# A change to a kernel

A Trainium2 kernel in raw Bass. Each change is traced through the code before it is run; then its result is given, and at the end why.

## The inputs

The reference program's inputs, by name, type and shape:

~~~text
x: float32 [6250, 256]
src: int32 [100000]
dst: int32 [100000]
edge_attr_16: float32 [100000, 16]
edge_attr_4: float32 [100000, 4]
L0_gnn_W_n: float32 [256, 256]
L0_gnn_attn_l: float32 [8, 32, 4]
L0_gnn_attn_r: float32 [8, 32, 4]
L0_gnn_attn_m: float32 [8, 16, 4]
L1_gnn_pW0: float32 [256, 256]
L1_gnn_pb0: float32 [256]
L1_gnn_lW0: float32 [256, 256]
L1_gnn_lb0: float32 [256]
L1_gnn_rW0: float32 [256, 256]
L1_gnn_pW1: float32 [256, 256]
L1_gnn_pb1: float32 [256]
L1_gnn_lW1: float32 [256, 256]
L1_gnn_lb1: float32 [256]
L1_gnn_rW1: float32 [256, 256]
L1_gnn_pW2: float32 [256, 256]
L1_gnn_pb2: float32 [256]
L1_gnn_lW2: float32 [256, 256]
L1_gnn_lb2: float32 [256]
L1_gnn_rW2: float32 [256, 256]
L1_gnn_ln_w: float32 [256]
L1_gnn_ln_b: float32 [256]
~~~

## The kernel

This version passes the check below. Parts that the changes do not touch are left out, as marked.

~~~python
import numpy as np
import concourse.bass as bass
from concourse import mybir
from contextlib import ExitStack
from itertools import count
fp32 = mybir.dt.float32
int32 = mybir.dt.int32
uint8 = mybir.dt.uint8
ALU = mybir.AluOpType
ACT = mybir.ActivationFunctionType
AX = mybir.AxisListType
P = 128
# ... lines 13 to 15 left out
BLOCKS = -(-N // P)
# ... lines 17 to 25 left out
TABLE = BLOCKS * P + P
# ... lines 27 to 36 left out
PASS_COLS = [512, 512, 512, 512]
PASSES = len(PASS_COLS)
PASS_AT = [sum(PASS_COLS[:part]) for part in range(PASSES)]
DENSE, HALF = sum(PASS_COLS), max(PASS_COLS)
DENSE_BLOCKS = DENSE // P
PITCH = N * P // E
LANES, LANE, DEPTH = 4, 32, 2
WIDTH = LANES * DEPTH
MARGIN = 40
# ... lines 46 to 48 left out
FIRST_TILE = (DENSE - MARGIN) // PITCH
WORK = -(-(LAST_TILE - FIRST_TILE - BEGUN) // WIDTH) + 1
BEGUN_PAIRS = BEGUN // DEPTH
OWN = FIRST_TILE + -(-(DENSE - PITCH * FIRST_TILE + MARGIN) // (DEPTH * PITCH)) * DEPTH
TURNED = 3 * P
PLACES = CHUNKS * TILES
PLACE_OFF = -FIRST_TILE % DEPTH
# ... lines 56 to 59 left out
assert PITCH * E == N * P and PITCH * FIRST_TILE + MARGIN <= DENSE and FIRST_TILE + PAIRED <= PLACES
# ... lines 61 to 70 left out
SPAN = OWN + 2 * RUN
SWEEP = OWN + RUN
NOWHERE = float(1 << 24)
# ... lines 74 to 86 left out
ROOT_SEED = float(0x5f3759df)
NEWTON = 7
PHASE_NUMBERS = count()
class Mem:
    pass
class Count:
    def __init__(self, sem, buffers):
        self.sem, self.buffers = sem, buffers
    def done(self, n):
        return self.buffers + n + 1
    def free(self, n):
        return n + 1
def phase(nc, name, **sems):
    stack = ExitStack()
    made = Mem()
    made.of = {}
    name = f"{name}{next(PHASE_NUMBERS)}"
    for key, buffers in sems.items():
        sem = nc.alloc_semaphore(f"{name}_{key}")
        made.of[key] = sem if buffers is None else Count(sem, buffers)
        if buffers:
            nc.gpsimd.sem_inc(sem, buffers)
    handles = [c.sem if isinstance(c, Count) else c for c in made.of.values()]
    def clear():
        nc.clear_and_free_semaphores(handles)
        nc.all_engine_barrier()
    stack.callback(clear)
    nc.all_engine_barrier()
    return stack, stack.enter_context(nc.Block()), made.of
def hold(eng, sem, value):
    eng.wait_ge(sem, value)
    eng.nop(nofuse=True)
def group_rows(ap):
    return ap.rearrange("(g j p) d -> g p j d", p=P, j=GROUP)
def prepare(nc, m, a):
    stack, block, s = phase(nc, "prepare", zeroed=0, iota=0, dv=0, weights=None, left_in=None, right_in=None, edge_weights=None, indices=None, others=None, pairs=None,
                            x0=None, x1=None, x2=None, x3=None, x4=None, x5=None, x6=None, put0=None, put1=None,
                            tr_w=0, wt_done=0, fold=0, folded=0, stats=0, mv=0, sqrt=0, rstd=0, shift=0, h=0, trans=0, ht=0,
                            mm=0, evac=0, sides=0, blank=0, conv=0, flag=0, flag_far=0, odd=0,
                            no_run=0, key=0, key_t=0, facts=0, key_rows=0, fact_put=None)
    x_g = group_rows(a["x"])
    index_loads = 11
    def pair_cols(q):
        return min(2, BLOCKS - 2 * q) * D
    def product(n):
        return m.ps[:, 4 + n % 4, :]
    def rows_free(eng, n):
        g = n // GROUP
        if n % GROUP == 0 and g >= 2:
            eng.wait_ge(s[f"put{g % 2}"], 32 * (g // 2))
    with stack:
        @block.gpsimd
        def _(pool):
            nc.gpsimd.iota(m.step[:], [[-1, P]], base=0, channel_multiplier=1,
                           allow_small_or_imprecise_dtypes=True)
            nc.gpsimd.iota(m.iota_p[:], [[0, 1]], base=0, channel_multiplier=1,
                           allow_small_or_imprecise_dtypes=True).then_inc(s["iota"].sem, 1)
            pool.wait_ge(s["zeroed"].sem, 1)
            for h in range(HEADS):
                pool.dma_start(m.attn_diag[h % 4 * HD:(h % 4 + 1) * HD, h // 4, HEADS * KINDS + h * KINDS:HEADS * KINDS + (h + 1) * KINDS],
                               a["L0_gnn_attn_r"][h]).then_inc(s["right_in"], 16)
            blanks = m.node_rows.rearrange("p k j c -> p (k j) c")[:, :, 0:WIDE].rearrange("p r (h c) -> p r h c", c=HW)
            nc.gpsimd.memset(blanks[:, :, :, HD], 0.0).then_inc(s["blank"].sem, 1)
            def load_list(out, in_):
                pool.dma_start(out, in_).then_inc(s["indices"], 16)
            edge_dst = a["dst_edges"].rearrange("c e -> (c e)")
            pool.dma_start(m.pair_dram.rearrange("(n o) -> n o", o=1),
                           bass.AP(tensor=edge_dst.tensor, offset=edge_dst.offset + FIRST_TILE * P, ap=[[DEPTH * P, PAIRS], [1, 1]]),
                           allow_slow_non_contiguous=True).then_inc(s["pairs"], 16)
            pool.wait_ge(s["no_run"].sem, 1)
            load_list(m.first[:, 1:CHUNKS], a["chunk_first"][:, 1:CHUNKS])
            load_list(m.first_all[:, 1:CHUNKS], a["chunk_first"][:, 1:CHUNKS].to_broadcast([P, CHUNKS - 1]))
            load_list(m.dst, a["dst"])
            load_list(m.lin_a, a["dst_line"])
            load_list(m.lin_b, a["dst_line_before"])
            load_list(m.last_all, a["chunk_last"].to_broadcast([P, CHUNKS]))
            load_list(m.floor_all, a["chunk_floor"].to_broadcast([P, CHUNKS]))
            load_list(m.lin_c[0:P - 1], edge_dst[RUN:RUN + (P - 1) * LINE].rearrange("(q j) -> q j", j=LINE))
            load_list(m.lin_c[P - 1:P, 0:REAL - RUN], edge_dst[(P - 1) * LINE + RUN:E].rearrange("(o j) -> o j", o=1))
            load_list(m.src[:], a["src"])
            nc.gpsimd.iota(m.iota_row[:], [[1, VIEW]], base=0, channel_multiplier=0,
                           allow_small_or_imprecise_dtypes=True)
            nc.gpsimd.iota(m.lane_at[:, 0:1], [[0, 1]], base=-window_base(0), channel_multiplier=1,
                           allow_small_or_imprecise_dtypes=True)
            nc.gpsimd.iota(m.lane_at[:, 1:WORK], [[-WIDTH * PITCH, WORK - 1]], base=-window_base(1), channel_multiplier=1,
                           allow_small_or_imprecise_dtypes=True)
            nc.gpsimd.iota(m.base_all, [[DEPTH * PITCH, PLACE_GROUPS], [0, DEPTH]],
                           base=PITCH * FIRST_TILE - MARGIN - (FIRST_TILE + PLACE_OFF) * PITCH, channel_multiplier=0,
                           allow_small_or_imprecise_dtypes=True).then_inc(s["iota"].sem, 1)
            pool.wait_ge(s["pairs"], 16)
            load_list(m.pair_first, m.pair_dram[None, :].to_broadcast([P, PAIRS]))
            for t in range(TILES):
                pool.dma_start(m.attn_edge[t * FEATS:(t + 1) * FEATS, t, :].rearrange("f (h n) -> f h n", n=KINDS),
                               a["L0_gnn_attn_m"].rearrange("h f t -> f h t")).then_inc(s["edge_weights"], 16)
            pool.wait_ge(s["dv"].sem, 1)
            pool.dma_start(m.right_dram[BLOCKS * P:TABLE], m.zeros).then_inc(s["fact_put"], 16)
            pool.dma_start(m.flag_dram[0:RUN].rearrange("(o n) -> o n", o=1), m.far_flags[0:1, 0:RUN]).then_inc(s["fact_put"], 16)
            pool.dma_start(m.flag_dram[RUN + CHUNKS * CHUNK:].rearrange("(o n) -> o n", o=1),
                           m.far_flags[0:1, 0:RUN + 1]).then_inc(s["fact_put"], 16)
            pool.dma_start(m.keys_dram[0:RUN].rearrange("(o e) -> o e", o=1), m.no_key[0:1]).then_inc(s["fact_put"], 16)
            pool.dma_start(m.keys_dram[RUN + P * OWN:].rearrange("(o e) -> o e", o=1), m.no_key[0:1]).then_inc(s["fact_put"], 16)
            pool.wait_ge(s["conv"].sem, 5)
            pool.dma_start(m.at_dram, m.pair).then_inc(s["fact_put"], 16)
            pool.wait_ge(s["flag_far"].sem, 1)
            pool.dma_start(m.flag_dram[RUN:RUN + CHUNKS * CHUNK].rearrange("(p n) -> p n", p=P), m.lin_f).then_inc(s["fact_put"], 16)
            pool.wait_ge(s["key_rows"].sem, 1)
            pool.dma_start(m.keys_dram[RUN:RUN + P * P].rearrange("(t e) -> t e", e=P), m.key_rows).then_inc(s["fact_put"], 16)
            pool.dma_start(m.keys_dram[RUN + P * P:RUN + 2 * P * P].rearrange("(t e) -> t e", e=P), m.key_rest).then_inc(s["fact_put"], 16)
            pool.dma_start(m.keys_dram[RUN + 2 * P * P:RUN + P * OWN].rearrange("(t e) -> t e", e=P),
                           m.key_tail[0:OWN - 2 * P]).then_inc(s["fact_put"], 16)
            pool.wait_ge(s["edge_weights"], 16 * TILES)
            pool.wait_ge(s["fact_put"], 16 * 10)
        @block.sync
        def _(sp):
            def load(out, in_):
                sp.dma_start(out, in_).then_inc(s["others"], 16)
            def load_rows(g):
                rows = x_g[g:g + 1].rearrange("o p j d -> (o p) j d")
                sp.dma_start(m.root[:, g * GROUP:(g + 1) * GROUP, :], rows).then_inc(s[f"x{g}"], 16)
            def load_layer(l):
                for half, w in ((0, f"L1_gnn_pW{l}"), (1, f"L1_gnn_rW{l}")):
                    load(m.w_pr[:, l, :, half * D:(half + 1) * D], a[w].rearrange("(k p) n -> p k n", p=P))
                for half, w in ((0, f"L1_gnn_pb{l}"), (1, f"L1_gnn_lb{l}")):
                    load(m.bias[:, l, half * D:(half + 1) * D], a[w][None, :].to_broadcast([P, D]))
                load(m.w_l[:, l], a[f"L1_gnn_lW{l}"].rearrange("(k p) n -> p k n", p=P))
            def store(g, first, end):
                at = g * GROUP
                sp.wait_ge(s["evac"].sem, s["evac"].done(at + end - 1))
                sp.wait_ge(s["sides"].sem, s["sides"].done(at + end - 1))
                for out, cols in ((m.table0, slice(0, ROW)), (m.right_dram, slice(ROW, ROW + 32))):
                    rows = out[(at + first) * P:(at + end) * P].rearrange("(j p) d -> p j d", p=P)
                    sp.dma_start(rows, m.node_rows[:, g % 2, first:end, cols]).then_inc(s[f"put{g % 2}"], 16)
            load_rows(0)
            sp.dma_start(m.w_node[:, :, 0:D], a["L0_gnn_W_n"].rearrange("(k p) n -> p k n", p=P)).then_inc(s["weights"], 16)
            for g in range(1, GROUPS):
                load_rows(g)
            for g in range(GROUPS - 1):
                store(g, 0, GROUP)
                if g < LAYERS:
                    load_layer(g)
            load(m.ln_w[:], a["L1_gnn_ln_w"][None, :].to_broadcast([P, D]))
            load(m.ln_b[:], a["L1_gnn_ln_b"][None, :].to_broadcast([P, D]))
            store(GROUPS - 1, 0, 4)
            store(GROUPS - 1, 4, GROUP)
            sp.wait_ge(s["others"], 16 * (5 * LAYERS + 2))
            sp.wait_ge(s["put0"], 32 * ((GROUPS + 1) // 2) + 32)
            sp.wait_ge(s["put1"], 32 * (GROUPS // 2))
        @block.scalar
        def _(act):
            act.wait_ge(s["zeroed"].sem, 1)
            for h in range(HEADS):
                act.dma_start(m.attn_diag[h % 4 * HD:(h % 4 + 1) * HD, h // 4, h * KINDS:(h + 1) * KINDS],
                              a["L0_gnn_attn_l"][h]).then_inc(s["left_in"], 16)
            def root_of(g):
                act.wait_ge(s["mv"].sem, s["mv"].done((g + 1) * GROUP - 1))
                if not g:
                    act.wait_ge(s["dv"].sem, 1)
                nc.scalar.activation(m.std[:, g, :], m.mv[:, g, :, 1], ACT.Sqrt, bias=m.eps_ln[:, 0:1]).then_inc(s["sqrt"].sem, 1)
# ... lines 245 to 275 left out
        def _(dve):
# ... lines 277 to 298 left out
            def windows(piece):
                conv = s["conv"].sem
                if piece == 0:
                    dve.wait_ge(s["indices"], 16 * index_loads)
                    dve.wait_ge(s["iota"].sem, 2)
                    nc.vector.tensor_copy(m.first_f, m.first_all)
                    nc.vector.memset(m.shift_by[:], 0.0).then_inc(conv, 1)
                elif piece == 1:
                    dve.wait_ge(conv, 1)
                    nc.vector.tensor_scalar(m.window_p[:], m.first_f, m.iota_p[:, 0:1], None, ALU.add)
# ... lines 309 to 322 left out
                elif piece == 5:
                    dve.wait_ge(conv, 5)
                    nc.vector.scalar_tensor_tensor(m.odd_at, m.place, float(DEPTH * PITCH + 2 * MARGIN), m.odd_low, ALU.is_ge, ALU.add)
                    nc.vector.tensor_scalar(m.odd_pair, m.pair, float(LANE), None, ALU.is_ge)
                elif piece == 6:
                    for j in range(LANES):
                        rows = slice(j * LANE, (j + 1) * LANE)
                        for some, pairs in ((m.lane_at[rows, 0:1], slice(j, min(j + 1, BEGUN_PAIRS))),
                                            (m.lane_at[rows, 1:WORK], slice(BEGUN_PAIRS + j, PAIRS, LANES))):
                            if pairs.start < pairs.stop:
                                nc.vector.scalar_tensor_tensor(some, m.pair_first[rows, pairs], float(-j * LANE), some, ALU.add, ALU.add)
            def run_facts(piece):
# ... lines 335 to 340 left out
                elif piece == 2:
                    dve.wait_ge(s["conv"].sem, 2)
                    nc.vector.tensor_scalar(m.odd_gap, m.shift_by[:], float(P), None, ALU.is_gt)
# ... lines 344 to 347 left out
                elif piece == 4:
                    nc.vector.tensor_scalar(m.odd_span, m.first_all, float(P), None, ALU.add).then_inc(odd, 1)
# ... lines 350 to 354 left out
            def key_facts(piece):
                key = s["key"].sem
                if piece == 0:
                    nc.vector.tensor_scalar(m.key_far, m.dst[:, 0:OWN], float(DENSE), NOWHERE, ALU.is_ge, ALU.mult)
                    nc.vector.scalar_tensor_tensor(m.key, m.src[:, 0:OWN], float(DENSE), m.dst[:, 0:OWN],
# ... lines 360 to 366 left out
                elif piece == 3:
                    nc.vector.tensor_copy(m.key_rest, m.ps[:, 3, P:2 * P])
                    nc.vector.tensor_copy(m.key_tail[0:OWN - 2 * P], m.ps[0:OWN - 2 * P, 3, 3 * P:4 * P])
# ... lines 370 to 377 left out
            dve.wait_ge(s["iota"].sem, 1)
# ... lines 379 to 397 left out
            scale_of(1)
            for n in range(BLOCKS):
                if n % GROUP == GROUP - 1 and n // GROUP + 2 < GROUPS:
                    scale_of(n // GROUP + 2)
                evacuate(n)
                fresh = [k for k in ([n + 17] if n > 2 else [2 * GROUP + 2 * n, 2 * GROUP + 2 * n + 1]) if k < BLOCKS]
                for k in fresh:
                    statistics(k)
                for k in fresh:
                    moments(k)
                if n >= LISTS_FROM and n % 2 == 0:
                    i = (n - LISTS_FROM) // 2
                    if i < 7:
                        windows(i)
                    elif i < 13:
                        run_facts(i - 7)
                    elif i < 17:
                        key_facts(i - 13)
            dve.wait_ge(s["facts"].sem, 1)
            dve.wait_ge(s["key_rows"].sem, 1)
        @block.tensor
        def _(pe):
            def turn(q):
                if q >= 3:
                    pe.wait_ge(s["ht"].sem, s["ht"].done(q - 3))
                for n in range(2 * q, min(2 * q + 2, BLOCKS)):
                    pe.wait_ge(s["h"].sem, s["h"].done(n))
                    for k in range(2):
                        at = (n % 2 * 2 + k) * P
                        last = nc.tensor.transpose(m.ps[:, q % 3, at:at + P], m.root[:, n, k * P:(k + 1) * P], m.ident[:])
                last.then_inc(s["trans"].sem, 1)
            def multiply(n):
                q, at = divmod(n, 2)
                pe.wait_ge(s["ht"].sem, s["ht"].done(q))
                if not n:
                    pe.wait_ge(s["folded"].sem, 1)
                if n >= 4:
                    pe.wait_ge(s["sides"].sem, s["sides"].done(n - 4))
                for k in range(2):
                    last = nc.tensor.matmul(product(n)[:, 0:D + 64], m.node_hT[:, q % 3, at * D + k * P:at * D + (k + 1) * P],
                                            m.w_node[:, k, :],
                                            start=(k == 0), stop=(k == 1))
                last.then_inc(s["mm"].sem, 1)
            pe.wait_ge(s["weights"], 16)
            pe.wait_ge(s["dv"].sem, 2)
            for k in range(2):
                for j in range(2):
                    last = nc.tensor.transpose(m.ps[:, 4 + j, k * P:(k + 1) * P],
                                               m.w_node[:, k, j * P:(j + 1) * P], m.ident[:])
            last.then_inc(s["tr_w"].sem, 1)
            pe.wait_ge(s["wt_done"].sem, 1)
            pe.wait_ge(s["left_in"], 16 * HEADS)
            pe.wait_ge(s["right_in"], 16 * HEADS)
            for k in range(2):
                for j in range(2):
                    last = nc.tensor.matmul(m.ps[:, 6 + k, 0:2 * HEADS * KINDS], m.w_nodeT[:, j, k * P:(k + 1) * P],
                                            m.attn_diag[:, j, :], start=(j == 0), stop=(j == 1))
            last.then_inc(s["fold"].sem, 1)
            for q in range(2):
                turn(q)
            for n in range(BLOCKS):
                if n % 2 == 0 and n + 4 < BLOCKS:
                    turn(n // 2 + 2)
                multiply(n)
                if n == LISTS_FROM + 30:
                    pe.wait_ge(s["odd"].sem, 3)
                    nc.tensor.matmul(m.ps[0:1, 3, 2 * P:2 * P + 1], m.odd[:], m.ones[:], start=True, stop=True)
                    pe.wait_ge(s["key"].sem, 2)
                    nc.tensor.transpose(m.ps[:, 3, P:2 * P], m.key[:, P:2 * P], m.ident[:])
                    nc.tensor.transpose(m.ps[0:OWN - 2 * P, 3, 3 * P:4 * P], m.key[:, 2 * P:OWN], m.ident[:])
                    nc.tensor.transpose(m.ps[:, 3, 0:P], m.key[:, 0:P], m.ident[:]).then_inc(s["key_t"].sem, 1)
def gather_chunk(pool, m, s, c, k, cols, table):
    for t in range(TILES):
        at = c * TILES + t
# ... lines 472 to 481 stand in the diff
        return bass.AP(tensor=view.tensor, offset=view.offset + offset, ap=[list(rows)] + steps)
    r, kind = divmod(piece, 3)
    counted, before = s["counted"].sem, 5 * r - 2 if r else 0
    if kind == 0:
        if r:
            dve.wait_ge(counted, before)
        else:
            dve.wait_ge(s["keys"], 16)
        nc.vector.tensor_tensor(m.same.rearrange("p (s i) -> p s i", s=RUN_PART),
                                m.keys[:, None, 0:SWEEP].to_broadcast([P, RUN_PART, SWEEP]),
                                moved(m.keys[:], RUN_PART * r + 1, [[1, RUN_PART], [1, SWEEP]]), ALU.is_equal).then_inc(counted, 1)
        return
    first = before + 1 + (2 if r else 1) * (kind - 1)
    total, view = ((m.later, moved(m.same, RUN, [[1, OWN], [SWEEP, RUN_PART]])),
                   (m.earlier, moved(m.same, RUN - 1 - RUN_PART * r, [[1, OWN], [SWEEP - 1, RUN_PART]])))[kind - 1]
    dve.wait_ge(counted, first)
    nc.vector.tensor_reduce(m.some if r else total, view, AX.X, ALU.add).then_inc(counted, 1)
    if r:
        dve.wait_ge(counted, first + 1)
        nc.vector.tensor_tensor(total, total, m.some, ALU.add).then_inc(counted, 1)
COUNTED = 5 * RUN_PARTS - 2
def place_cells(nc, dve, m, s):
# ... lines 504 to 512 stand in the diff
def there(n):
    return not isinstance(n, int) or 0 <= n < BLOCKS
def blocks_alone(eng, first, second):
    for n in range(-1, 2):
        first(n)
        second(n)
    with eng.Fori(2, BLOCKS - 1) as n:
        first(n)
        second(n)
    for n in range(BLOCKS - 1, BLOCKS + 2):
        first(n)
        second(n)
def block_rows(ap, n):
    return ap[bass.ds(n * P, P)]
def of_block(tile, n):
    return tile[:, bass.ds(n, 1), :].rearrange("p o c -> p (o c)")
def transpose_block(nc, m, bank, rows):
    for k in range(2):
        last = nc.tensor.transpose(m.ps[:, bank, k * P:(k + 1) * P], rows[:, k * P:(k + 1) * P], m.ident[:])
    return last
def project_transposed(nc, act, m, s, n):
    act.wait_ge(s["htrans"].sem, s["htrans"].done(n))
    act.wait_ge(s["proj"].sem, s["proj"].free(n))
    nc.scalar.activation(m.b_hT[:], m.ps[:, 4, 0:D], ACT.Copy).then_inc(s["ht"].sem, 1)
def project_relu(nc, act, m, s, n):
    act.wait_ge(s["evac"].sem, s["evac"].done(n))
    nc.scalar.activation(m.b_msg[:], m.b_msg[:], ACT.Relu).then_inc(s["relu"].sem, 1)
def project_transpose(nc, pe, m, s, n):
    pe.wait_ge(s["h"].sem, s["h"].done(n))
    pe.wait_ge(s["ht"].sem, s["ht"].free(n))
    transpose_block(nc, m, 4, m.b_h).then_inc(s["htrans"].sem, 1)
def project_multiply(nc, pe, m, s, l, n):
    pe.wait_ge(s["ht"].sem, s["ht"].done(n))
    pe.wait_ge(s["evac"].sem, s["evac"].free(n))
    for k in range(2):
        last = nc.tensor.matmul(m.ps[:, 5, :], m.b_hT[:, k * P:(k + 1) * P], m.w_pr[:, l, k, :], start=(k == 0), stop=(k == 1))
    last.then_inc(s["proj"].sem, 1)
def project_bias(nc, dve, m, s, l, n):
    dve.wait_ge(s["proj"].sem, s["proj"].done(n))
    dve.wait_ge(s["put_free"].sem, s["put_free"].free(n))
    nc.vector.tensor_tensor(m.b_msg[:], m.ps[:, 5, 0:D], m.bias[:, l, 0:D], ALU.add)
    nc.vector.tensor_tensor(of_block(m.root, n), m.ps[:, 5, D:2 * D], m.bias[:, l, D:2 * D], ALU.add).then_inc(s["evac"].sem, 1)
def project_store(sp, m, s, table, n):
    sp.wait_ge(s["relu"].sem, s["relu"].done(n))
    sp.dma_start(block_rows(table, n), m.b_msg[:]).then_inc(s["put"], 16)
def project_stored(sp, s, n):
    hold(sp, s["put"], 16 * n + 16)
    sp.sem_inc(s["put_free"].sem, 1)
def norm_statistics(nc, dve, m, s, rows, n):
    nc.vector.bn_stats(m.b_bn[:], rows).then_inc(s["stats"].sem, 1)
    hold(dve, s["stats"].sem, s["stats"].done(n))
    nc.vector.bn_aggr(m.b_mv[:], m.b_bn[:]).then_inc(s["mv"].sem, 1)
def norm_scale(nc, dve, m, s, n):
    dve.wait_ge(s["std"].sem, s["std"].done(n))
    nc.vector.reciprocal(m.b_rstd[:], m.b_std[:]).then_inc(s["rstd"].sem, 1)
    dve.wait_ge(s["rstd"].sem, s["rstd"].done(n))
    nc.vector.scalar_tensor_tensor(m.b_shift[:], m.b_mv[:, 0:1], -1.0, m.b_rstd[:], ALU.mult, ALU.mult).then_inc(s["shift"].sem, 1)
def norm_sqrt(nc, act, m, s, n):
    act.wait_ge(s["mv"].sem, s["mv"].done(n))
    nc.scalar.activation(m.b_std[:], m.b_mv[:, 1:2], ACT.Sqrt, bias=m.eps_ln[:, 0:1]).then_inc(s["std"].sem, 1)
def norm_apply(nc, act, m, s, rows, func, n):
    act.wait_ge(s["shift"].sem, s["shift"].done(n))
    act.wait_ge(s["h_free"].sem, s["h_free"].free(n))
    nc.scalar.activation(m.b_h[:], rows, func, bias=m.b_shift[:, 0:1], scale=m.b_rstd[:, 0:1]).then_inc(s["h"].sem, 1)
NORM_SEMS = dict(stats=0, mv=0, std=0, rstd=0, shift=0)
def newton_steps(n):
    return [n * NEWTON + i + 1 for i in range(NEWTON)]
def inverse_sqrt(nc, dve, m, s, n):
    newton, at = s["newton"].sem, newton_steps(n)
    y, half, cube = m.b_inv_norm[:], m.b_half[:], m.b_cube[:]
    nc.vector.tensor_scalar(half, m.b_norm2[:], -0.5, None, ALU.mult)
    nc.vector.tensor_scalar(y.bitcast(int32), m.b_norm2[:].bitcast(int32), 1, None, ALU.logical_shift_right).then_inc(newton, 1)
    dve.wait_ge(newton, at[0])
    nc.vector.tensor_scalar(y.bitcast(int32), y.bitcast(int32), -1.0, ROOT_SEED, ALU.mult, ALU.add).then_inc(newton, 1)
# ... lines 587 to 592 left out
class AttentionNodes:
# ... lines 594 to 624 left out
    def vector(nc, dve, m, s):
# ... lines 626 to 628 left out
        def second(n):
# ... lines 630 to 638 left out
            nc.vector.reciprocal(m.inv_deg[:, bass.ds(n, 1)], m.b_degree[:])
# ... lines 640 to 663 left out
class LayerNodes:
# ... lines 665 to 708 left out
    def vector(self, nc, dve, m, s):
# ... lines 710 to 712 left out
        def second(n):
            if there(n):
                dve.wait_ge(s["lmm"].sem, s["lmm"].done(n))
                nc.vector.scalar_tensor_tensor(m.b_o[:], m.ps[:, 2, 0:D], m.inv_deg[:, bass.ds(n, 1)], of_block(m.root, n),
# ... lines 717 to 789 left out
def cols_done(d):
    part, some = divmod(d, BLOCKS)
    return PASS_AT[part] * BLOCKS + some * PASS_COLS[part] if part < PASSES else DENSE * BLOCKS
def steps_done(q):
    early = cols_done(DENSE_EARLY)
    cols = min(DENSE * BLOCKS, early + (DENSE * BLOCKS - early) * (q + 1) // DENSE_LAST)
# ... lines 796 to 849 left out
def layers(nc, m, a):
# ... lines 851 to 868 left out
    with stack:
        @block.gpsimd
        def _(pool):
            for w in sweeps:
                table_done(pool, w.l)
                for v in range(w.chunk0 * DEPTH, (w.chunk0 + WORK) * DEPTH):
# ... lines 875 to 877 left out
                    for j, t in enumerate(quad_tiles(v)):
                        pool.indirect_dma_start(m.quad_ring[:, k, j, :], None, m.tables[w.l],
                                                bass.IndirectOffsetOnAxis(ap=m.src[:, t:t + 1], axis=0)).then_inc(s[f"rows{k}"], 16)
        @block.sync
        def _(sp):
            def bunch(g):
# ... lines 884 to 889 left out
                sp.dma_start(m.a_small[:, g % BUNCHES],
                             m.adj[j * P:(j + BUNCH) * P, PASS_AT[part]:PASS_AT[part] + HALF].rearrange("(j p) d -> p j d", p=P)
# ... lines 892 to 1045 left out
        def _(dve):
# ... lines 1047 to 1059 left out
            def merge(w, q):
                u, base = w.chunk0 + q, window_base(q)
                again = 2 * MARGIN if q else 0
                fresh = min(window_cols(q), BLOCKS * P - base) - again
# ... lines 1064 to 1067 left out
                leaving = (base + again + fresh - 1) // P - TURNED // P
# ... lines 1069 to 1073 left out
                for start, cols, add in [(*x, True) for x in ring_pieces(base, again)] + [(*x, False) for x in ring_pieces(base + again, fresh)]:
# ... lines 1075 to 1100 left out
            def finish(w, i):
# ... lines 1102 to 1108 left out
                nc.vector.tensor_scalar(m.b_degree[:], m.b_degree[:], float(D), NORM_EPS * NORM_EPS, ALU.mult, ALU.max).then_inc(s["length"].sem, 1)
# ... lines 1110 to 1216 left out
def attention(nc, m, a):
    stack, block, s = phase(nc, "attend", rows0=None, rows1=None, rows2=None, rows3=None, rows4=None, rows5=None, rows6=None,
# ... lines 1219 to 1224 left out
                            keys=None, zeros=0, zeroed=None, counted=0, built=None)
# ... lines 1226 to 1236 left out
    def at_step(c, later):
        n = slot_at.get(c - later)
# ... lines 1239 to 1248 left out
    with stack:
        @block.gpsimd
        def _(pool):
            placed = 0
            for c in range(CHUNKS):
# ... lines 1254 to 1256 left out
                if c >= BUILD_FROM:
                    if not placed:
                        pool.wait_ge(s["counted"].sem, COUNTED + 2)
                        pool.wait_ge(s["zeroed"], 16 * ZERO_STORES)
                    last = (OWN - LATE_CELLS) * (c + 1 - BUILD_FROM) // (CHUNKS - BUILD_FROM)
                    place_edges(pool, m, s, range(placed, last))
                    placed = last
            place_edges(pool, m, s, range(placed, OWN))
            pool.wait_ge(s["built"], 16 * OWN)
        @block.sync
        def _(sp):
            def load(c):
# ... lines 1269 to 1275 left out
                sp.dma_start(m.right[:, k, :], m.right_dram[bass.ds(first, P)]).then_inc(sem, 16)
                sp.dma_start(m.e_featT[:, k, :], featT[c:c + 1].rearrange("o f e -> (o f) e")).then_inc(sem, 16)
                sp.dma_start(m.e_mask[:, k, :], mask[c:c + 1].rearrange("o p n -> (o p) n")).then_inc(sem, 16)
                sp.dma_start(m.flags[:, k, :], bass.AP(tensor=m.flag_dram.tensor, offset=m.flag_dram.offset + c * CHUNK,
# ... lines 1280 to 1285 left out
            def window_out(c):
# ... lines 1287 to 1290 left out
                sp.dma_start(m.sums[bass.ds(at, P)], m.sums_out[:, c % 2, :]).then_inc(s[f"store{c % 2}"], 16)
# ... lines 1292 to 1307 left out
            sp.dma_start(m.keys[:], bass.AP(tensor=m.keys_dram.tensor, offset=m.keys_dram.offset,
                                            ap=[[OWN, P], [1, SPAN]])).then_inc(s["keys"], 16)
# ... lines 1310 to 1313 left out
            for c in range(steps):
# ... lines 1315 to 1320 left out
                if ZERO_FROM <= c < ZERO_FROM + ZERO_STORES:
                    if c == ZERO_FROM:
                        sp.wait_ge(s["zeros"].sem, 1)
                    pieces = BLOCKS * DENSE // (4 * ZEROS * ZERO_STORES)
                    first = (c - ZERO_FROM) * pieces * 4 * ZEROS
                    sp.dma_start(m.adj.rearrange("(p r) d -> p (r d)", p=P)[:, first:first + pieces * 4 * ZEROS].rearrange("p (k n) -> p k n", k=pieces),
# ... lines 1327 to 1606 left out
def any_tile(nc, m, a, name, cols, table, into, attend):
# ... lines 1608 to 1611 left out
    with stack:
        @block.sync
        def _(sp):
            with sp.Fori(0, tiles) as t:
                sp.wait_ge(s["edges_free"].sem, s["edges_free"].free(t))
                sp.dma_start(m.g_dst_bc, m.dst_tiles[bass.ds(t, 1)].to_broadcast([P, P])).then_inc(s["edges"], 16)
                sp.dma_start(m.g_featT, a["feat_tiles"][bass.ds(t, 1)].rearrange("o f e -> (o f) e")).then_inc(s["edges"], 16)
                sp.dma_start(m.g_mask, a["mask_tiles"][bass.ds(t, 1)].rearrange("o p n -> (o p) n")).then_inc(s["edges"], 16)
        @block.gpsimd
        def _(pool):
            with pool.Fori(0, tiles) as t:
                hold(pool, s["uniq"].sem, s["uniq"].done(t))
                pool.indirect_dma_start(m.g_rows[:, 0:cols], None, table,
                                        bass.IndirectOffsetOnAxis(ap=m.g_src, axis=0)).then_inc(s["got"], 16)
                if attend == "max":
                    pool.indirect_dma_start(m.g_right, None, m.right_dram,
                                            bass.IndirectOffsetOnAxis(ap=m.g_dst, axis=0)).then_inc(s["got"], 16)
                if attend == "sum":
                    pool.indirect_dma_start(m.g_max, None, m.max_dram,
                                            bass.IndirectOffsetOnAxis(ap=m.g_dst, axis=0)).then_inc(s["got"], 16)
                width = HEADS if attend == "max" else SUMC if weigh else D
                pool.indirect_dma_start(m.g_old[:, 0:width], None, into,
                                        bass.IndirectOffsetOnAxis(ap=m.g_dst, axis=0)).then_inc(s["got"], 16)
                hold(pool, s["merged"].sem, s["merged"].done(t))
                pool.indirect_dma_start(into, bass.IndirectOffsetOnAxis(ap=m.g_once, axis=0), m.g_old[:, 0:width], None,
                                        bounds_check=TABLE - 1, oob_is_err=False).then_inc(s["put"], 16)
# ... lines 1638 to 1660 left out
        def _(dve):
            with dve.Fori(0, tiles) as t:
# ... lines 1663 to 1669 left out
                nc.vector.tensor_copy(m.g_src, m.src[:, bass.ds(t, 1)])
                link(nc.vector.tensor_copy(m.g_dst, m.dst_all[:, bass.ds(t, 1)]))
# ... lines 1672 to 1675 left out
                link(nc.vector.tensor_scalar(m.g_dups, m.g_dups, float(TABLE), None, ALU.mult))
                link(nc.vector.tensor_tensor(m.g_dups, m.g_dups, m.g_dstf, ALU.add))
                nc.vector.tensor_copy(m.g_once, m.g_dups).then_inc(s["uniq"].sem, 1)
                gets = 32 if attend is None else 48
                dve.wait_ge(s["got"], gets * t + gets)
                if attend == "max":
                    dve.wait_ge(s["scores"].sem, s["scores"].done(t))
                    kinds = m.g_kinds
                    link(nc.vector.tensor_tensor(kinds, m.ps[:, 0, 0:32], m.g_rows[:, WIDE:ROW], ALU.add))
                    link(nc.vector.tensor_tensor(kinds, kinds, m.g_right, ALU.add))
                    kinds3 = kinds.rearrange("p (h n) -> p h n", n=KINDS)
                    link(nc.vector.tensor_tensor(kinds3, kinds3, m.g_mask[:, None, :].to_broadcast([P, HEADS, KINDS]), ALU.mult))
                    link(nc.vector.tensor_reduce(m.g_score0, kinds3, AX.X, ALU.add))
                    nc.vector.scalar_tensor_tensor(m.g_score, m.g_score0, SLOPE, m.g_score0, ALU.mult, ALU.max).then_inc(s["ready"].sem, 1)
                    dve.wait_ge(s["ready"].sem, s["ready"].done(t))
                    nc.vector.tensor_copy(m.g_scores[:, bass.ds(t, 1), :].rearrange("p o h -> p (o h)"), m.g_score)
                    dve.wait_ge(s["sT"].sem, s["sT"].done(t))
                    nc.vector.tensor_copy(m.g_scoreT, m.ps[0:HEADS, 1, 0:P]).then_inc(s["sTc"].sem, 1)
                    link(nc.vector.tensor_scalar(m.g_masked, m.g_same, FAR, -FAR, ALU.mult, ALU.add))
                    dve.wait_ge(s["rowmax"].sem, s["rowmax"].done(t))
                    wide = m.ps[:, 2:4, :].rearrange("p b n -> p (b n)").rearrange("p (h e) -> p h e", h=HEADS)
                    nc.vector.tensor_tensor(m.g_wide, wide, m.g_masked[:, None, :].to_broadcast([P, HEADS, P]), ALU.add).then_inc(s["same"].sem, 1)
                    dve.wait_ge(s["same"].sem, s["same"].done(t))
                    link(nc.vector.tensor_reduce(m.g_score0, m.g_wide, AX.X, ALU.max))
                    nc.vector.tensor_tensor(m.g_old[:, 0:HEADS], m.g_old[:, 0:HEADS], m.g_score0, ALU.max).then_inc(s["merged"].sem, 1)
                else:
                    if weigh:
                        link(nc.vector.tensor_tensor(m.g_score0, m.g_scores[:, bass.ds(t, 1), :].rearrange("p o h -> p (o h)"),
                                                     m.g_max, ALU.subtract))
                        nc.vector.memset(m.g_rows[:, WIDE:SUMC], 1.0)
                        link(nc.vector.tensor_copy(m.g_score, m.g_score0))
                        nc.vector.memset(m.g_kinds, 0.0).then_inc(s["first"].sem, 1)
                        dve.wait_ge(s["expd"].sem, s["expd"].done(t))
                        heads = m.g_rows[:, 0:WIDE].rearrange("p (h c) -> p h c", c=HW)
                        link(nc.vector.tensor_tensor(heads[:, :, 0:HD], heads[:, :, 0:HD],
                                                     heads[:, :, HD:HW].to_broadcast([P, HEADS, HD]), ALU.mult))
                    nc.vector.memset(m.g_kinds, 0.0).then_inc(s["ready"].sem, 1)
                    dve.wait_ge(s["summed"].sem, s["summed"].done(t))
                    width = SUMC if weigh else D
                    nc.vector.tensor_tensor(m.g_old[:, 0:width], m.g_old[:, 0:width], m.ps[:, 0, 0:width], ALU.add).then_inc(s["merged"].sem, 1)
                hold(dve, s["edges_free"].sem, s["edges_free"].done(t))
        if weigh:
            @block.scalar
            def _(act):
                with act.Fori(0, tiles) as t:
                    act.wait_ge(s["first"].sem, s["first"].done(t))
                    nc.scalar.activation(m.g_rows[:, 0:WIDE].rearrange("p (h c) -> p h c", c=HW)[:, :, HD],
                                         m.g_score, ACT.Exp, scale=1.0 / 3.0).then_inc(s["expd"].sem, 1)
def load_destinations(nc, m, a):
    stack, block, s = phase(nc, "dests", loaded=None)
    with stack:
        @block.sync
        def _(sp):
            sp.dma_start(m.dst_all, a["dst"]).then_inc(s["loaded"], 16)
            sp.wait_ge(s["loaded"], 16)
def any_start(nc, m, a, table, cols, value):
    stack, block, s = phase(nc, "fill", filled=0, stored=None)
    with stack:
        @block.vector
        def _(dve):
            nc.vector.memset(m.g_old[:, 0:cols], value).then_inc(s["filled"].sem, 1)
        @block.sync
        def _(sp):
            sp.wait_ge(s["filled"].sem, 1)
            for b in range(BLOCKS + 1):
                sp.dma_start(table[b * P:(b + 1) * P], m.g_old[:, 0:cols]).then_inc(s["stored"], 16)
            sp.wait_ge(s["stored"], 16 * (BLOCKS + 1))
def build(nc, a):
    m = Mem()
    def dram(name, *shape):
        return nc.dram_tensor(name, shape, fp32, kind="Internal").ap()
    m.table0 = dram("attention_table", BLOCKS * P, ROW)
    m.right_dram = dram("right_scores", TABLE, HEADS * KINDS)
    m.sums = dram("attention_sums", TABLE, SUMC)
    m.agg_dram = dram("message_sums", TABLE, D)
    m.tables = [dram(f"message_table{l}", BLOCKS * P, D) for l in range(LAYERS)]
    m.x1 = dram("x_after_attention", BLOCKS * P, D)
# ... lines 1753 to 1759 stand in the diff
    with ExitStack() as ctx:
        def sb(name, shape, dt=fp32):
            return ctx.enter_context(nc.sbuf_tensor(name, shape, dt))
        m.iota_row = sb("iota_row", [P, VIEW])
        m.lane_at = sb("lane_at", [P, WORK])
        m.iota_p = sb("iota_p", [P, 1])
        m.step = sb("step", [P, P])
        m.ident = sb("ident", [P, P])
        m.eps_ln = sb("eps_ln", [P, 1])
        m.ones = sb("ones", [P, 1])
        m.odd = sb("odd", [P, 1])
        m.irregular = sb("irregular", [1, 1], int32)
        m.w_node = sb("w_node", [P, 2, D + 64])
        m.attn_diag = sb("attn_diag", [P, 2, 64])
        m.attn_edge = sb("attn_edge", [TILES * FEATS, TILES, HEADS * KINDS])
        m.w_pr = sb("w_pr", [P, LAYERS, 2, 2 * D])
        m.w_l = sb("w_l", [P, LAYERS, 2, D])
        m.bias = sb("bias", [P, LAYERS, 2 * D])
        m.ln_w = sb("ln_w", [P, D])
        m.ln_b = sb("ln_b", [P, D])
        m.src = sb("src_index", [P, CHUNKS * TILES], int32)
        m.dst_rel = sb("dst_rel", [P, CHUNKS * TILES])
        m.first = sb("chunk_first", [1, CHUNKS], int32)
        m.window_p = sb("window_p", [P, CHUNKS])
        m.shift_by = sb("shift_by", [P, CHUNKS])
# ... lines 1785 to 1790 stand in the diff
        m.a_small = m.one_hot[:].rearrange("p k t e -> p (k t e)").bitcast(uint8).rearrange("p (g j n) -> p g j n", g=BUNCHES, j=BUNCH)
        m.shift_mat = sb("shift_mat", [P, 2, P])
        m.sums_out_t = sb("sums_out", [P, 2, SUMC])
        m.sums_out = m.sums_out_t[:]
        root = m.root[:].rearrange("p b c -> p (b c)")
        at = [COUNT_ROOT * D]
        def part(space, cols, dt=fp32):
            view = space[:, at[0]:at[0] + cols]
            at[0] += cols
            return view if dt is fp32 else view.bitcast(dt)
        m.same = part(root, RUN_PART * SWEEP)
        m.later, m.earlier, m.some = part(root, OWN), part(root, OWN), part(root, OWN)
        m.zero_floats = root[:, BLOCKS * D - ZEROS:]
        m.zero_rows = m.zero_floats.bitcast(uint8)
        assert at[0] <= BLOCKS * D - ZEROS
        m.mv = sb("mv", [P, GROUPS, GROUP, 2])
        m.std = sb("std", [P, GROUPS, GROUP])
        m.rstd = sb("rstd", [P, GROUPS, GROUP])
        m.shift = sb("shift", [P, GROUPS, GROUP])
        m.b_sums = sb("block_sums", [P, SUMC])
        m.b_x = sb("block_x", [P, D])
        m.b_o = sb("block_o", [P, D])
        m.b_h = sb("block_h", [P, D])
        m.b_hT = sb("block_hT", [P, D])
        m.b_aT = sb("block_aT", [P, D])
        m.b_ey = sb("block_ey", [P, D])
        m.b_msg = sb("block_msg", [P, D])
        m.b_bn = sb("block_bn", [P, 6])
        m.b_mv = sb("block_mv", [P, 2])
        m.b_weight = sb("block_weight", [P, HEADS])
        m.b_std = sb("block_std", [P, 1])
        m.b_rstd = sb("block_rstd", [P, 1])
        m.b_shift = sb("block_shift", [P, 1])
        m.b_norm2 = sb("block_norm2", [P, 1])
        m.b_half = sb("block_half", [P, 1])
        m.b_cube = sb("block_cube", [P, 1])
        m.b_inv_norm = sb("block_inv_norm", [P, 1])
        m.b_degree = sb("block_degree", [P, 1])
        ring_cols = RING * TILES * ROW
        ring = sb("ring", [P, ring_cols])
        m.ring = ring[:].rearrange("p (k t c) -> p k t c", k=RING, t=TILES)
        at[0] = 0
        m.w_nodeT = part(ring, 2 * D).rearrange("p (j n) -> p j n", j=2)
        m.dst = part(ring, CHUNKS * TILES, int32)
        m.lin_a = part(ring, CHUNKS * TILES, int32)
        m.lin_b = part(ring, CHUNKS * TILES, int32)
        m.lin_f = part(ring, CHUNKS * TILES)
        m.first_all = part(ring, CHUNKS, int32)
        m.first_f = part(ring, CHUNKS)
        m.zeros = part(ring, HEADS * KINDS)
        m.last_all = part(ring, CHUNKS, int32)
        m.floor_all = part(ring, CHUNKS, int32)
        m.lin_c = part(ring, LINE, int32)
        m.far_flags = part(ring, 2 * RUN)
        m.key = part(ring, OWN)
        m.key_far = part(ring, OWN)
        m.key_rows = part(ring, P)
        m.key_rest = part(ring, P)
        m.key_tail = part(ring, P)
        m.no_key = part(ring, RUN)
        m.odd_all = part(ring, 2 * CHUNKS * TILES + 3 * CHUNKS + LINE + PAIRED)
        m.odd_line = m.odd_all[:, 0:CHUNKS * TILES]
        m.odd_span = m.odd_all[:, CHUNKS * TILES:CHUNKS * TILES + CHUNKS]
        m.odd_floor = m.odd_all[:, CHUNKS * TILES + CHUNKS:CHUNKS * TILES + 2 * CHUNKS]
        m.odd_gap = m.odd_all[:, CHUNKS * TILES + 2 * CHUNKS:CHUNKS * TILES + 3 * CHUNKS]
        m.odd_run = m.odd_all[:, CHUNKS * TILES + 3 * CHUNKS:CHUNKS * TILES + 3 * CHUNKS + LINE]
        m.odd_at = m.odd_all[:, CHUNKS * TILES + 3 * CHUNKS + LINE:2 * CHUNKS * TILES + 3 * CHUNKS + LINE]
        m.odd_pair = m.odd_all[:, 2 * CHUNKS * TILES + 3 * CHUNKS + LINE:]
        m.odd_low = part(ring, CHUNKS * TILES)
        m.base_all = part(ring, PLACE_GROUPS * DEPTH)
        m.pair_first = part(ring, PAIRS, int32)
        m.pair = part(ring, PAIRED)
        m.place = m.base_all[:, PLACE_OFF:PLACE_OFF + PLACES]
        m.node_hT = part(ring, 6 * D).rearrange("p (j n) -> p j n", j=3)
# ... lines 1865 to 1933 left out
def kernel(**inputs):
# ... lines 1935 to 1973 left out
    a = {k[3:]: nc.dram_tensor(k, v.shape, _mybir.dt.from_np(v.dtype), kind="ExternalInput").ap() for k, v in arrays.items()}
    a["out"] = nc.dram_tensor("out", (BLOCKS * P, D), _mybir.dt.float32, kind="ExternalOutput").ap()
# ... lines 1976 to 1978 left out
~~~

## The check

Each version is built for the chip and then run in the instruction-level simulator with its race detector on. The run must end, and the outputs must be finite and agree with the reference within bounds. A version can fail by a data race, a semaphore race, a deadlock, NaN or inf, wrong values, a read of memory that it has not written, or a refusal by the build. The simulator fills memory that was never written with NaN and refuses most reads of bytes that still belong to an earlier tile. The race detector takes semaphore waits and drains, with what follows from them, as order. Queue order serves between TensorE's matmuls and transposes, except in the row-tile case below; on another engine it does not order a compute instruction's write after an earlier compute instruction's read, whatever the distance. It also counts as data races, when nothing orders them, two engines on one PSUM bank and 32-partition quadrant, reads included; two matmuls from different row tiles of one tiling mode into one bank and quadrant; and two Pool instructions in which different Q7 cores both read or both write the same 16 partitions, the cores being counted from each operand's start partition. A wait on an engine's compute instruction covers its earlier compute instructions. Most reads of SBUF or PSUM bytes last written under another tensor's name are refused, padding included.

## Change 1, to the kernel above

~~~diff
--- before.py
+++ after.py
@@ -472,10 +472,9 @@
         pool.indirect_dma_start(m.ring[:, k, t, 0:cols], None, table,
                                 bass.IndirectOffsetOnAxis(ap=m.src[:, at:at + 1], axis=0)).then_inc(s[f"rows{k}"], 16)
 def place_edges(pool, m, s, columns):
-    cells = m.adj.rearrange("n d -> (n d)")[:, None]
+    cells = m.adj_all.rearrange("n d -> (n d)")[:, None]
     for j in columns:
-        pool.indirect_dma_start(cells, bass.IndirectOffsetOnAxis(ap=m.cell[:, j:j + 1], axis=0), m.times[:, j:j + 1], None,
-                                bounds_check=BLOCKS * P * DENSE - 1, oob_is_err=False).then_inc(s["built"], 16)
+        pool.indirect_dma_start(cells, bass.IndirectOffsetOnAxis(ap=m.cell[:, j:j + 1], axis=0), m.times[:, j:j + 1], None).then_inc(s["built"], 16)
 def count_piece(nc, dve, m, s, piece):
     def moved(view, offset, steps):
         rows = view.ap[0]
@@ -504,9 +503,10 @@
     counted = s["counted"].sem
     dve.wait_ge(counted, COUNTED)
     nc.vector.tensor_scalar(m.times[:], m.earlier, 1.0, None, ALU.add)
+    nc.vector.tensor_scalar(m.spare[:], m.iota_p[:], float(BLOCKS * P * DENSE), None, ALU.add)
     nc.vector.scalar_tensor_tensor(m.later, m.later, NOWHERE, m.keys[:, RUN:RUN + OWN], ALU.mult, ALU.add).then_inc(counted, 1)
     dve.wait_ge(counted, COUNTED + 1)
-    nc.vector.tensor_copy(m.cell[:], m.later).then_inc(counted, 1)
+    nc.vector.tensor_scalar(m.cell[:], m.later, m.spare[:, 0:1], None, ALU.min).then_inc(counted, 1)
 def window(eng, m, c):
     return eng.value_load(m.first[0:1, bass.ds(c, 1)], min_val=0, max_val=BLOCKS * P - 1)
 NODE_SEMS = dict(htrans=1, ht=1, proj=1, evac=1, relu=0, put=None, put_free=1)
@@ -1753,7 +1753,8 @@
     m.max_dram = dram("score_maxima", TABLE, HEADS)
     m.flag_dram = dram("run_flags", CHUNKS * CHUNK + 2 * RUN + 1)
     m.keys_dram = dram("edge_keys", P * OWN + 2 * RUN)
-    m.adj = nc.dram_tensor("dense_adjacency", (BLOCKS * P, DENSE), uint8, kind="Internal").ap()
+    m.adj_all = nc.dram_tensor("dense_adjacency", (BLOCKS * P + 1, DENSE), uint8, kind="Internal").ap()
+    m.adj = m.adj_all[0:BLOCKS * P]
     m.at_dram = dram("edge_places", P, PAIRED)
     m.pair_dram = nc.dram_tensor("pair_first_nodes", (PAIRS,), int32, kind="Internal").ap()
     m.dst_tiles = a["dst_edges"].rearrange("c (t e) -> (c t) e", e=P)
@@ -1785,6 +1786,7 @@
         m.keys = sb("keys", [P, SPAN])
         m.cell = sb("cell", [P, OWN], int32)
         m.times = sb("times", [P, OWN], uint8)
+        m.spare = sb("spare_cell", [P, 1])
         m.inv_deg = sb("inv_deg", [P, BLOCKS])
         m.root = sb("root", [P, BLOCKS, D])
         m.one_hot = sb("one_hot", [P, 2, TILES, P])
~~~

### Trace

1. The hunks in order.
 - `place_edges`: the scatter target becomes `m.adj_all` flattened, and `bounds_check=BLOCKS * P * DENSE - 1, oob_is_err=False` goes. Semaphore `built` is unchanged.
 - `place_cells`: a new VectorE `tensor_scalar` writes `m.spare` from `m.iota_p`. The last instruction changes from a copy to a `min` with `m.spare[:, 0:1]`, still incrementing `counted`.
 - `build`: the DRAM tensor grows to `(BLOCKS * P + 1, DENSE)` uint8, and `m.adj` is its first `BLOCKS * P` rows.
 - `sb("spare_cell", [P, 1])`: 4 bytes of payload per partition.

2. Is `m.spare` written before it is read? Its writer sits between the `m.times` instruction and the `scalar_tensor_tensor` that increments `counted`. `dve.wait_ge(counted, COUNTED + 1)` waits on that later VectorE instruction, and a wait covers the engine's earlier ones. The pointer-scalar read in the `min` is therefore ordered. The Trainium skill's page on VectorE warns that a same-engine read after write needs a semaphore, and this one has it.

3. Is `m.iota_p` valid then? It is its own tensor, written by the Pool iota in `prepare`. That phase ends with `nc.all_engine_barrier()`, and `attend` is another phase. Closed.

4. Semaphore counts: `place_cells` still adds 2 to `counted`, since the new instruction has no increment. Pool's `wait_ge(s["counted"].sem, COUNTED + 2)` still means that `m.cell` is complete, and it covers `m.times` too. `built` still gets 16 per column and the final wait is `16 * OWN`.

5. Operands: fp32 input, an fp32 [P, 1] scalar, int32 output, all SBUF from partition 0. `tensor_scalar(..., m.iota_p[:, 0:1], None, ALU.add)` is the same form. Legal.

6. Values: spare for partition p is `BLOCKS * P * DENSE + p`, with DENSE = 4 × 512 = 2048. A wanted key `src * DENSE + dst` is below `BLOCKS * P * DENSE`, so `min` leaves it. A cell with `later` ≥ 1 gets at least `NOWHERE` = 16777216, and `key_far` adds the same for `dst >= DENSE`. N is left out; for keys to be separable from NOWHERE in the passing kernel, the table must lie below 2^24, so these fall to the spare value.

7. Bounds: the largest index is `BLOCKS * P * DENSE + 127`, and the extra row holds 2048 bytes. It is inside `m.adj_all`. `m.adj` starts at offset 0 with the old shape, so the zero stores and the loads keep their addresses. No printed line reads the extra row, so its never-zeroed bytes do no harm.

8. Within one scatter, column j names 128 cells. Wanted keys are unique after `later`, and spare cells differ by p. No cell repeats inside one DMA.

9. Across scatters: may columns j and j+1 write one spare cell? The cell depends on p alone, not on j. The loop `for j in columns` issues one DMA after another, each only incrementing `built`; the sole completion wait is after all OWN of them. Formerly an unwanted index was dropped by the bounds check, so the columns' written cells were disjoint.

10. Do the data bring this about? `m.keys` is read with `[[OWN, P], [1, SPAN]]`, so partition p owns edges p·OWN to p·OWN+OWN−1. OWN includes tiles reaching MARGIN = 40 nodes past DENSE, and those edges come last. Partition 127 then ends in a run of far edges, so its columns OWN−2 and OWN−1 both carry index `BLOCKS * P * DENSE + 127`. Duplicate edges in other partitions add more. With OWN issues the same byte is written repeatedly.

11. Is there an order between those writes? Both go from the Pool queue as software-generated DMAs. The Trainium skill's DMA page states that two DMAs through the same engine are not ordered in their writes, and that nothing orders DMAs over the 16 engines; only the completion semaphore does. No wait on `built` stands between column OWN−2 and column OWN−1. Thus there is an unordered write after write in DRAM. The values do not matter to any output, but the bytes are shared.

12. Weighing: values, bounds, space, `counted` and `built` all close. What stands is the overlap of scatter writes in the spare row, met as soon as two unwanted entries of one partition are issued without a wait. The remaining doubt is whether the detector follows a scatter's real cells or treats same-queue scatters as harmless; the passing version, with disjoint cells, does not settle that. The forecast is a data race between the indirect DMAs on the spare cells.

Verdict before the run: it fails with a data race (chance of passing: 39 in 100).

### Result

The version failed with a data race.

~~~text
RaceCondition: Single-core race (core 0)
WRITE(dense_adjacency) without proper synchronization with prior op WRITE(dense_adjacency) that updates attend1_built to 16, but this WRITE only waited on attend1_built >= 0. Both are SDMA packets (numbered per (queue, engine) ring, over the whole run, in the order their producers registered them): prior is packet #233 on SWDGE queue 0 (qPoolDynamic) engine 15; current is packet #234 on SWDGE queue 0 (qPoolDynamic) engine 15: same ring (engine 15), but no packet from #233 up to (not including) #234 carries DMB or WB, and a bit on the later packet itself orders nothing before it. Remedy: DMB or [cut]
Prior Instruction I-1847 :  PL DMACopy out=[dt.uint8@dense_adjacency_set:[[1, 12847104], [1, 1]]] in=[dt.uint8@times_set:[[261, 128], [1, 1]], dt.int32@cell_set:[[261, 128], [1, 1]], R[Pool_last_index_1845]] queue=qPoolDynamic mode=Copy oob_is_err=True cce_op=AluOpType.bypass single_packet=False ant_dge_precooked=False  update:S[attend1_built]+=16
Current Instruction I-1850 :  PL DMACopy out=[dt.uint8@dense_adjacency_set:[[1, 12847104], [1, 1]]] in=[dt.uint8@times_set+1:[[261, 128], [1, 1]], dt.int32@cell_set+1:[[261, 128], [1, 1]], R[Pool_last_index_1848]] queue=qPoolDynamic mode=Copy oob_is_err=True cce_op=AluOpType.bypass single_packet=False ant_dge_precooked=False  update:S[attend1_built]+=16
~~~

## Trying a fix

Steps 9 to 11 found this fault: I-1847 and I-1850 write `dense_adjacency` from columns 0 and 1, packets #233 and #234 on engine 15, without a wait between them. A repair needs one spare byte per entry, P * 261 in all, which preserves overlapping scatters without `bounds_check` and `oob_is_err=False`.

~~~diff
--- before.py
+++ after.py
@@ -504,8 +504,15 @@
     dve.wait_ge(counted, COUNTED)
     nc.vector.tensor_scalar(m.times[:], m.earlier, 1.0, None, ALU.add)
-    nc.vector.tensor_scalar(m.spare[:], m.iota_p[:], float(BLOCKS * P * DENSE), None, ALU.add)
+    spare, width, steps = s["spare"].sem, 1, 0
+    nc.vector.tensor_scalar(m.some[:, 0:1], m.iota_p[:], float(BLOCKS * P * DENSE), None, ALU.add).then_inc(spare, 1)
+    while width < OWN:
+        steps += 1
+        dve.wait_ge(spare, steps)
+        more = min(width, OWN - width)
+        nc.vector.tensor_scalar(m.some[:, width:width + more], m.some[:, 0:more], float(P * width), None, ALU.add).then_inc(spare, 1)
+        width += more
     nc.vector.scalar_tensor_tensor(m.later, m.later, NOWHERE, m.keys[:, RUN:RUN + OWN], ALU.mult, ALU.add).then_inc(counted, 1)
     dve.wait_ge(counted, COUNTED + 1)
-    nc.vector.tensor_scalar(m.cell[:], m.later, m.spare[:, 0:1], None, ALU.min).then_inc(counted, 1)
+    nc.vector.tensor_tensor(m.cell[:], m.later, m.some, ALU.min).then_inc(counted, 1)
 def window(eng, m, c):
     return eng.value_load(m.first[0:1, bass.ds(c, 1)], min_val=0, max_val=BLOCKS * P - 1)
@@ -1223,5 +1230,5 @@
                             sums=None, floors=0, recips=0, norm=0, x1=0, stats=0, mv=0, var=0, newton=0, inv_norm=0, shift=0,
                             h=0, x1_put=None, htrans=0, ht=0, proj=0, evac=0, relu=0, put=None,
-                            keys=None, zeros=0, zeroed=None, counted=0, built=None)
+                            keys=None, zeros=0, zeroed=None, counted=0, built=None, spare=0)
     featT = a["edge_attr_16"]
     mask = a["edge_attr_4"]
@@ -1754,5 +1761,5 @@
     m.flag_dram = dram("run_flags", CHUNKS * CHUNK + 2 * RUN + 1)
     m.keys_dram = dram("edge_keys", P * OWN + 2 * RUN)
-    m.adj_all = nc.dram_tensor("dense_adjacency", (BLOCKS * P + 1, DENSE), uint8, kind="Internal").ap()
+    m.adj_all = nc.dram_tensor("dense_adjacency", (BLOCKS * P - (-P * OWN // DENSE), DENSE), uint8, kind="Internal").ap()
     m.adj = m.adj_all[0:BLOCKS * P]
     m.at_dram = dram("edge_places", P, PAIRED)
@@ -1787,5 +1794,4 @@
         m.cell = sb("cell", [P, OWN], int32)
         m.times = sb("times", [P, OWN], uint8)
-        m.spare = sb("spare_cell", [P, 1])
         m.inv_deg = sb("inv_deg", [P, BLOCKS])
         m.root = sb("root", [P, BLOCKS, D])
~~~

Entry (p, j) gets `BLOCKS * P * DENSE + P * j + p`, so no two scatters share a spare byte. The 33408 bytes fit in 17 rows, and every index stays below 2^24, exact in fp32. `m.some` is free once COUNTED is reached; each doubling waits for the previous one. `counted` keeps its totals. The risks are one more semaphore and a left-out user of `m.some`'s columns in `root`; both look small. Chance of passing: 86 in 100.

The patched version passed the check.

The pass shows that one spare byte per entry is enough. That a repair "needs" it says too much: waits on `built` between the scatters would also order the writes, at the price of their overlap. The patch cures the fault: it adds no order between scatters, keeps them without `bounds_check` and `oob_is_err=False`, and gives up nothing of the change but the one-row spare area, now 17 rows, and the `m.spare` tensor. It costs ten VectorE instructions with nine waits and a semaphore. That left-out lines leave `m.some` alone was a guess; the pass speaks for it. The patched version was not run on a chip.

## Why change 1 failed

The deciding rule is stated by the Trainium skill's DMA page: DMAs through one engine are not ordered in their writes, and only the completion semaphore orders them. Before the change, `bounds_check` with `oob_is_err=False` dropped the unwanted entries, so the scatters in flight wrote disjoint cells and needed no wait.

On a chip the unordered writes would occur, but no printed line reads the spare row, so no harm to the output follows from this (not run).

The trace in hindsight. Steps 9 to 11 decided it, and they hold. The pair that step 10 picked, "its columns OWN−2 and OWN−1", is legitimate, but the message reports columns 0 and 1, the first two. With OWN = 261 the printed formulas give PITCH = 8, on average 16 edges per node, so partition 127 starts at edge 127 × 261 = 33147, near node 2071 and past DENSE. All its columns are then likely unwanted; the edge lists are not printed.

Step 6 rested on the left-out N; the message settles it: 12847104 / 2048 = 6273 rows, one of them spare, and 6272 × 2048 = 12845056 is below 2^24 = 16777216.

Step 12's doubt whether same-queue scatters count is settled: they do. That the checker goes by a scatter's real cells is likely, since the patched version still issues the scatters into one tensor without waits, with distinct cells, and passes.

To carry over. When a scatter's dropped out-of-bounds entries are redirected to spare cells, check that the cells are distinct over all scatters in flight, not only within one DMA, unless a completion wait separates them.
